# A change to a kernel

A Trainium2 kernel in raw Bass. Each change is traced through the code before it is run; then its result is given, and at the end why.

## The inputs

The reference program's inputs, by name, type and shape:

~~~text
L0_attn_a_hidden_states: float32 [16, 1024, 256]
L0_attn_a_Wq: float32 [256, 256]
L0_attn_a_Wk: float32 [256, 256]
L0_attn_a_Wv: float32 [256, 256]
L0_attn_a_Wb: float32 [256, 4]
L0_attn_a_conv_q_w: float32 [256, 4]
L0_attn_a_conv_k_w: float32 [256, 4]
L0_attn_a_conv_v_w: float32 [256, 4]
L0_attn_a_local_w: float32 [256, 7]
L0_attn_a_mid_w: float32 [256, 25]
L0_attn_a_r_w1: float32 [312, 624]
L0_attn_a_r_b1: float32 [624]
L0_attn_a_r_w2: float32 [624, 16]
L0_attn_a_r_b2: float32 [16]
L0_attn_a_mix_w: float32 [4, 64]
L0_attn_a_onorm_w: float32 [64]
L0_attn_a_Wo: float32 [256, 256]
L0_attn_b_w_qkv: float32 [768, 256]
L0_attn_b_w_out: float32 [256, 256]
L0_ffn_slot_init: float32 [64, 256]
L0_ffn_slot_scale: float32 [64, 1]
L0_ffn_w1: float32 [128, 512]
L0_ffn_b1: float32 [128]
L0_ffn_w2: float32 [64, 128]
L0_ffn_b2: float32 [64]
L0_ffn_gru_wih: float32 [768, 256]
L0_ffn_gru_whh: float32 [768, 256]
L0_ffn_gru_bih: float32 [768]
L0_ffn_gru_bhh: float32 [768]
L0_ffn_wv: float32 [256, 256]
L0_ffn_bv: float32 [256]
L0_ffn_wo: float32 [256, 256]
L0_ffn_bo: float32 [256]
L0_ffn_tau: float32 [1]
~~~

## The kernel

This version passes the check below. Parts that the changes do not touch are left out, as marked.

~~~python
from collections import namedtuple
from contextlib import ExitStack
import numpy as np
import concourse.bass as bass
from concourse import mybir
ALU = mybir.AluOpType
ACT = mybir.ActivationFunctionType
AX = mybir.AxisListType
F32 = mybir.dt.float32
BF16 = mybir.dt.bfloat16
P = 128
SEQS, L, D = 16, 1024, 256
# ... lines 13 to 30 left out
AH, AD = 16, 16
# ... lines 32 to 55 left out
    for here, after in zip(nums, nums[1:] + [None]):
# ... lines 57 to 183 left out
                                     start=(a == 0), stop=(a == HALVES - 1))
                for a in range(HALVES):
                    last = nc.tensor.matmul(ps[0:SLOTS, 4, 0:D], hsT[:, a, :], whhT[:, a, 2 * D:],
                                            start=(a == 0), stop=(a == HALVES - 1))
                last.then_inc(s.pe, 1)
                for c in range(HALVES):
                    for a in range(HALVES):
                        nc.tensor.matmul(ps[:, 5 + c, 0:D], wv[:, a, c * P:(c + 1) * P], woT[:, a, :],
                                         start=(a == 0), stop=(a == HALVES - 1))
                for a in range(HALVES):
                    last = nc.tensor.matmul(ps[0:SLOTS, 7, 0:D], bvb[:, a, :], woT[:, a, :],
                                            start=(a == 0), stop=(a == HALVES - 1))
                last.then_inc(s.pe, 1)
    clear(nc, s)
def norm_statistics(nc, k, s, settle, x, u):
    pair = slice(2 * u, 2 * u + 2)
    for t in (2 * u, 2 * u + 1):
        last = nc.vector.bn_stats(k.stats[:, t, :], x[:, t, :])
    settle(last)
    for t in (2 * u, 2 * u + 1):
        last = nc.vector.bn_aggr(k.mv[:, t, :], k.stats[:, t, :])
    settle(last)
    nc.vector.tensor_scalar(k.vare[:, pair], k.mv[:, pair, 1], EPS, None, ALU.add).then_inc(s.var, 1)
def inverse_deviations(nc, k, s, pool):
    for u in range(T // 2):
        pair = slice(2 * u, 2 * u + 2)
        pool.wait_ge(s.var, u + 1)
        nc.gpsimd.tensor_tensor(k.rstd[:, pair], k.vare[:, pair], k.mhalf[:, 0:2], ALU.pow).then_inc(s.rstd, 1)
def normalise(nc, k, s, dve, x, u):
    dve.wait_ge(s.rstd, u + 1)
    for t in (2 * u, 2 * u + 1):
        nc.vector.tensor_scalar(k.xn[:, t, 0:D], x[:, t, :], k.mv[:, t, 0:1], k.rstd[:, t:t + 1],
                                ALU.subtract, ALU.mult)
def add_and_normalise(nc, k, s, dve, settle, out):
    for u in range(T // 2):
        dve.wait_ge(s.out, u + 1)
        xs = k.x1[:, 2 * u:2 * u + 2, :].rearrange("p t d -> p (t d)")
        settle(nc.vector.tensor_tensor(xs, xs, out(u), ALU.add))
        norm_statistics(nc, k, s, settle, k.x1, u)
        if u:
            normalise(nc, k, s, dve, k.x1, u - 1)
    normalise(nc, k, s, dve, k.x1, T // 2 - 1)
def turn_normed_pe(nc, k, ps, s):
    for n in range(NB):
        for a in range(HALVES):
            for i in range(BANK // P):
                last = nc.tensor.transpose(ps[:, 4 + HALVES * n + a, i * P:(i + 1) * P],
                                           k.xn[:, n * (BANK // P) + i, a * P:(a + 1) * P], k.ident[:])
            last.then_inc(s.xn_turned, 1)
def turn_normed_act(nc, k, ps, s, act):
    for n in range(NB):
        act.wait_ge(s.xn_turned, HALVES * n + 1)
        nc.scalar.activation(k.xnT[:, 0, n * BANK:(n + 1) * BANK], ps[:, 4 + HALVES * n, :], ACT.Copy).then_inc(s.xn0, 1)
def turn_normed_dve(nc, k, ps, s, dve):
    for n in range(NB):
        dve.wait_ge(s.xn_turned, HALVES * n + 2)
        nc.vector.tensor_copy(k.xnT[:, 1, n * BANK:(n + 1) * BANK], ps[:, 4 + HALVES * n + 1, :]).then_inc(s.xn1, 1)
def first_norm(nc, k, s, io):
    with nc.Block() as block:
        @block.scalar
        def _(act):
            act.wait_ge(io.loaded, 16)
            act.wait_ge(io.stored, 16)
            nc.scalar.activation(k.x1[:].rearrange("p t d -> p (t d)"), k.x0[:].rearrange("p t d -> p (t d)"), ACT.Copy)
        @block.vector
        def _(dve):
            settle = chain_of(dve, s.dve)
            dve.wait_ge(io.loaded, 16)
            for u in range(T // 2):
                norm_statistics(nc, k, s, settle, k.x0, u)
                if u:
                    normalise(nc, k, s, dve, k.x0, u - 1)
            normalise(nc, k, s, dve, k.x0, T // 2 - 1)
        @block.gpsimd
        def _(pool):
            inverse_deviations(nc, k, s, pool)
    nc.sync.sem_clear(range(io.loaded.num, io.stored.num + 1))
    clear(nc, s)
def substitution_tensors(m):
    def two_squares(ap):
# ... lines 264 to 270 stand in the diff
        settle(nc.vector.tensor_tensor(product[:, 0:i, 0:i], block_a[:, i:i + 1, 0:i].to_broadcast([P, i, i]),
                                       X[:, 0:i, 0:i].rearrange("p j c -> p c j"), ALU.mult))
        last = nc.vector.tensor_reduce(X[:, i, 0:i], product[:, 0:i, 0:i], AX.X, ALU.add)
        if i < rows[-1]:
            settle(last)
    return last
def project_and_convolve(nc, k, m, rep, pre, A, bounce, ps, s):
    def channel_major(ap):
        return ap.rearrange("p t d -> p (t d)").rearrange("p (a l) -> p a l", a=HALVES)
    vT, acc = channel_major(m.delta_tm), channel_major(m.ev[:])
    sq = [channel_major(m.local_tm), channel_major(m.mid_tm)]
    outs = [m.kT, vT, m.qT]
    AB = 6
    GRAM = (4, 0, 2, 4)
    BETA, SS = slice(0, T * H), (slice(2 * T * H, 3 * T * H), slice(4 * T * H, 5 * T * H))
    with nc.Block() as block:
        @block.gpsimd
        def _(pool):
            nc.gpsimd.memset(pre[:, :, :, 0:3], 0.0).then_inc(s.padded, 1)
            pool.wait_ge(s.padded, 1)
            nc.gpsimd.memset(rep[:, :, 0:PAD + SHIFTS - 1], 0.0).then_inc(s.padded, 1)
            X = substitution_tensors(m)[2]
            pool.wait_ge(s.sums, 1)
            nc.gpsimd.memset(X, 0.0).then_inc(s.unit, 1)
            pool.wait_ge(s.unit, 1)
            nc.gpsimd.memset(X.rearrange("p i j -> p (i j)")[:, 0:CHUNK * CHUNK:CHUNK + 1], 1.0).then_inc(s.unit, 1)
        @block.sync
        def _(sp):
            sp.wait_ge(s.padded, 2)
            sp.wait_ge(s.silu, 2 * HALVES)
            for sh in range(SHIFTS):
                for g in range(P // CG):
                    sp.dma_start(rep[CG * sh:CG * (sh + 1), g::P // CG, PAD + sh:PAD + L],
                                 vT[CG * g:CG * (g + 1), :, 0:L - sh]).then_inc(s.rep, 16)
            sp.wait_ge(s.a, T)
            for b in range(BLOCKS):
                part = slice(CHUNK * b, CHUNK * (b + 1))
                sp.dma_start(bounce[0, b].rearrange("g r c -> r g c"),
                             by_blocks(A, P)[part, :, part]).then_inc(s.blocks_out, 16)
            sp.wait_ge(s.rep, 16 * SHIFTS * (P // CG))
            sp.wait_ge(s.blocks_out, 16 * BLOCKS)
            block_a = substitution_tensors(m)[0]
            sp.wait_ge(s.turned, T)
            sp.dma_start(block_a, bounce[0].rearrange("b g r c -> (b g) r c")).then_inc(s.blocks, 16)
        @block.tensor
        def _(pe):
            def to_token_major(i):
                pe.wait_ge(s.silu, HALVES * (i + 1))
                if i == 0:
                    pe.wait_ge(s.a, 6)
                for u in range(T // 2):
                    if i == 1:
                        pe.wait_ge(s.tm, u + 1)
                    for j in range(2):
                        for a in range(HALVES):
                            last = nc.tensor.transpose(ps[:, u, j * D + a * P:j * D + (a + 1) * P],
                                                       outs[i][:, a, (2 * u + j) * P:(2 * u + j + 1) * P], k.ident[:])
                    last.then_inc(s.turned, 1)
            def sums_of_squares(i):
                for a in range(HALVES):
                    pe.wait_ge(s.squared, HALVES * i + a + 1)
                    for t in range(T):
                        first = SS[i].start + t * H + 2 * a
                        last = nc.tensor.matmul(ps[:, AB, first:first + 2], sq[i][:, a, t * P:(t + 1) * P], k.ones2[:],
                                                start=False, stop=True, skip_group_check=True)
                last.then_inc(s.sums, 1)
            turn_normed_pe(nc, k, ps, s)
            for i, w in enumerate((k.wk, k.wv, k.wq)):
                for a in range(HALVES):
                    for n in range(NB):
                        u = (i * HALVES + a) * NB + n
                        if u < NB:
                            pe.wait_ge(s.xn0, n + 1)
                            pe.wait_ge(s.xn1, n + 1)
                        if u >= 4:
                            pe.wait_ge(s.pre, u - 3)
                        for c in range(HALVES):
                            last = nc.tensor.matmul(ps[:, u % 4, :], w[:, c, a * P:(a + 1) * P],
                                                    k.xnT[:, c, n * BANK:(n + 1) * BANK],
                                                    start=(c == 0), stop=(c == HALVES - 1))
# ... lines 351 to 414 left out
        def _(dve):
# ... lines 416 to 456 left out
            substitute(nc, dve, settle, m, range(1, EARLY_ROWS))
    clear(nc, s)
def long_convolutions(nc, k, m, rep, TT, bounce, ps, s):
# ... lines 460 to 467 left out
    with nc.Block() as block:
# ... lines 469 to 532 left out
        def _(dve):
            settle = chain_of(dve, s.dve)
            substitute(nc, dve, settle, m, range(EARLY_ROWS, CHUNK)).then_inc(s.inverse, 1)
# ... lines 536 to 1062 left out
                for n in range(NB):
                    act.wait_ge(s.h_ps, n + 1)
                    nc.scalar.activation(hT[:, n * BANK:(n + 1) * BANK], ps[:, n, :], ACT.Gelu,
                                         bias=k.hbias[:, 0:1]).then_inc(s.h, 1)
                act.wait_ge(s.shifted, 1)
                nc.scalar.activation(alpha[:].rearrange("p t n -> p (t n)"), alpha[:].rearrange("p t n -> p (t n)"),
                                     ACT.Exp).then_inc(s.exp, 1)
                for n in range(NB):
                    act.wait_ge(s.at_ps, n + 1)
                    nc.scalar.activation(alphaT[:, n * BANK:(n + 1) * BANK], ps[0:SLOTS, 4 + n, :],
                                         ACT.Copy).then_inc(s.alphat, 1)
                act.wait_ge(s.rz_in, 1)
                nc.scalar.activation(rz[:], rz[:], ACT.Tanh, scale=0.5).then_inc(s.rz, 1)
                act.wait_ge(s.n_in, 1)
                nc.scalar.activation(new[:], new[:], ACT.Tanh).then_inc(s.n, 1)
            @block.vector
            def _(dve):
                settle = chain_of(dve, s.dve)
                turn_normed_dve(nc, k, ps, s, dve)
                dve.wait_ge(s.logits, 1)
                settle(nc.vector.tensor_tensor(lg[:], ps[:, 2, :].rearrange("p (t n) -> p t n", t=T),
                                               k.b2[:].unsqueeze(1).to_broadcast([P, T, SLOTS]), ALU.add))
                settle(nc.vector.tensor_scalar(lg[:], lg[:], k.invtau[:, 0:1], None, ALU.mult))
                for t in range(T):
                    last = nc.vector.max(top[:, t, :], lg[:, t, :])
                settle(last)
                nc.vector.tensor_tensor(alpha[:], lg[:], top[:, :, 0:1].to_broadcast([P, T, SLOTS]),
                                        ALU.subtract).then_inc(s.shifted, 1)
                for t in range(T):
                    last = nc.vector.match_replace(left[:, t, :], top[:, t, :], lg[:, t, :], NEG)
                settle(last)
                settle(nc.vector.tensor_tensor(left[:], left[:], lg[:], ALU.not_equal))
                dve.wait_ge(s.exp, 1)
                settle(nc.vector.tensor_tensor(alpha[:], alpha[:], left[:], ALU.mult))
                settle(nc.vector.tensor_reduce(total[:], alpha[:], AX.X, ALU.add))
                settle(nc.vector.reciprocal(total[:], total[:]))
                nc.vector.tensor_tensor(alpha[:], alpha[:], bc(total[:], SLOTS), ALU.mult).then_inc(s.alpha, 1)
                dve.wait_ge(s.gathered, 1)
                settle(nc.vector.tensor_scalar(wsum[:], ps[0:SLOTS, 3, D:D + 1], 1e-8, None, ALU.add))
                settle(nc.vector.reciprocal(wsum[:], wsum[:]))
                nc.vector.tensor_scalar(gi[:], ps[0:SLOTS, 3, 0:D], wsum[:, 0:1], None, ALU.mult).then_inc(s.gi, 1)
                dve.wait_ge(s.git_ps, 1)
                nc.vector.tensor_copy(giT[:].rearrange("p a n -> p (a n)"), ps[:, 6, 0:HALVES * SLOTS]).then_inc(s.git, 1)
                dve.wait_ge(s.gates, 1)
                nc.vector.tensor_tensor(rz[:], ps[0:SLOTS, 0, :], k.grz[:], ALU.add).then_inc(s.rz_in, 1)
                dve.wait_ge(s.rz, 1)
                settle(nc.vector.tensor_scalar(rz[:], rz[:], 0.5, 0.5, ALU.mult, ALU.add))
                settle(nc.vector.tensor_tensor(mem[:], rz[:, 0:D], k.hn[:], ALU.mult))
                settle(nc.vector.tensor_tensor(mem[:], mem[:], k.bihn[:], ALU.add))
                dve.wait_ge(s.gates, 2)
                nc.vector.tensor_tensor(new[:], ps[0:SLOTS, 1, 0:D], mem[:], ALU.add).then_inc(s.n_in, 1)
                dve.wait_ge(s.n, 1)
                settle(nc.vector.tensor_tensor(mem[:], k.hs[:], new[:], ALU.subtract))
                settle(nc.vector.tensor_tensor(mem[:], mem[:], rz[:, D:2 * D], ALU.mult))
                nc.vector.tensor_tensor(mem[:], mem[:], new[:], ALU.add).then_inc(s.mem, 1)
                dve.wait_ge(s.memt_ps, 1)
                nc.vector.tensor_copy(memT[:].rearrange("p a n -> p (a n)"), ps[:, 6, 0:HALVES * SLOTS]).then_inc(s.memt, 1)
                dve.wait_ge(s.values_ps, 1)
                nc.vector.tensor_tensor(values[:], ps[0:SLOTS, 7, 0:D], k.bvo[:], ALU.add).then_inc(s.values, 1)
                if store is None:
                    add_and_normalise(nc, k, s, dve, settle, lambda u: ps[:, u, :])
                else:
                    for u in range(T // 2):
                        dve.wait_ge(s.out, u + 1)
                        xs = k.x1[:, 2 * u:2 * u + 2, :].rearrange("p t d -> p (t d)")
                        nc.vector.tensor_tensor(xs, xs, ps[:, u, :], ALU.add).then_inc(s.x_out, 1)
            if store is None:
                @block.gpsimd
                def _(pool):
                    inverse_deviations(nc, k, s, pool)
            else:
                @block.sync
                def _(sp):
                    sp.dma_start(k.x0[:], load).then_inc(io.loaded, 16)
                    sp.wait_ge(s.x_out, T // 2)
                    sp.dma_start(store, k.x1[:]).then_inc(io.stored, 16)
    clear(nc, s)
GH = 4
AG = AH // GH
NBUF = 3
# ... lines 1143 to 1149 stand in the diff
def softmax_attention(nc, k, ps, s, stacked):
    with ExitStack() as tmp:
        def sb(name, shape, dt=F32):
            return tmp.enter_context(nc.sbuf_tensor(name, shape, dt))
        qs = sb("sa_qs", [P, NBUF, GH, L], BF16)
        ks = sb("sa_ks", [P, NBUF, GH, L], BF16)
        va = sb("sa_va", [P, T, AH, AD + 1])
        nm = sb("sa_nm", [P, 2, T, GH, 2])
        otm = sb("sa_otm", [P, T, D])
        rec = sb("sa_rec", [P, BANK // P, GH])
        osb = sb("sa_o", [P, BANK])
        mr = sb("sa_mr", [GH, BANK])
        mp = sb("sa_mp", [GH, 2, 3, L], BF16)
        with ExitStack() as early:
            parts = [early.enter_context(nc.sbuf_tensor(f"sa_parts{i}", [P, 3, HALVES, L], BF16)) for i in range(2)]
            pt = early.enter_context(nc.sbuf_tensor("sa_pt", [P, 2, GH, BANK], F32))
            rest = pt[:].rearrange("p b j l -> p (b j) l")
            pe_use, dve_use = [0], [0]
            def take(pe):
                if pe_use[0] >= RING:
                    pe.wait_ge(s.ring_free, pe_use[0] - RING + 1)
                pe_use[0] += 1
                return ps[:, (pe_use[0] - 1) % RING, :]
            def give(dve):
                dve_use[0] += 1
                dve.wait_ge(s.ring_ready, dve_use[0])
                return ps[:, (dve_use[0] - 1) % RING, :]
            def max_pe(pe, g, first, n):
                if first == 0:
                    pe.wait_ge(stacked[g], 16 * 2 * NCOMB * 2)
                    if g == 0:
                        pe.wait_ge(s.rest, 2 * HALVES * NB)
                for t, j, c in PIECES[first:first + n]:
                    bank = take(pe)
                    w = min(BANK, (t + 1) * P - c * BANK)
                    diagonal = c == t * P // BANK
                    last = nc.tensor.matmul(bank[:, 0:w], qs[0:NCOMB * AD, g % NBUF, j, t * P:(t + 1) * P],
                                            ks[0:NCOMB * AD, g % NBUF, j, c * BANK:c * BANK + w],
                                            start=True, stop=not diagonal, skip_group_check=True)
                    if diagonal:
                        last = nc.tensor.matmul(bank[:, w - P:w], k.identb[:, 0:P], k.causal[:], start=False,
                                                stop=True, skip_group_check=True)
                    last.then_inc(s.ring_ready, 1)
            def max_dve(dve, g, first, n):
                for t, j, c in PIECES[first:first + n]:
                    bank = give(dve)
                    w = min(BANK, (t + 1) * P - c * BANK)
                    nc.vector.tensor_reduce(nm[:, g % 2, t, j, c:c + 1], bank[:, 0:w], AX.X, ALU.max,
                                            negate=True).then_inc(s.ring_free, 1)
            def turn_max_pe(pe, g):
                pe.wait_ge(s.nm, g + 1)
                for n in range(NB):
                    bank = take(pe)
                    for i in range(BANK // P):
                        last = nc.tensor.transpose(bank[0:GH, i * P:(i + 1) * P],
                                                   nm[:, g % 2, n * (BANK // P) + i, :, 0], k.ident[:])
                    last.then_inc(s.ring_ready, 1)
            def turn_max_dve(dve, settle, g):
                late = nm[:, g % 2, BANK // P:T]
                dve.wait_ge(s.ring_free, dve_use[0])
                nc.vector.tensor_tensor(late[:, :, :, 0], late[:, :, :, 0], late[:, :, :, 1], ALU.min)\
                    .then_inc(s.nm, 1)
                if g >= 2:
                    dve.wait_ge(s.m_rows, 16 * 3 * (g - 1))
                for n in range(NB):
                    bank = give(dve)
                    cols = slice(n * BANK, (n + 1) * BANK)
                    settle(nc.vector.tensor_copy(mp[:, g % 2, 0, cols], bank[0:GH, :]))
                    nc.vector.tensor_tensor(mr[:], bank[0:GH, :], mp[:, g % 2, 0, cols], ALU.subtract)\
                        .then_inc(s.ring_free, 1)
                    dve.wait_ge(s.ring_free, dve_use[0])
# ... lines 1221 to 1236 stand in the diff
                    last = nc.tensor.matmul(ps[:, RING + j, off:BANK], ks[0:QROWS, g % NBUF, j, kt * P:(kt + 1) * P],
                                            qs[0:QROWS, g % NBUF, j, n * BANK + off:(n + 1) * BANK],
                                            start=True, stop=not diagonal, skip_group_check=True)
                    if diagonal:
                        last = nc.tensor.matmul(ps[:, RING + j, off:off + P], k.identb[:, 0:P], k.causalT[:],
                                                start=False, stop=True, skip_group_check=True)
                    last.then_inc(s.scores, 1)
            def sums_pe(pe, g, st):
                n, kt = STEPS[st]
                off = max(0, kt * P - n * BANK)
                if kt == 0 and g * NB + n:
                    pe.wait_ge(s.o_out, g * NB + n)
                pe.wait_ge(s.exp, (g * len(STEPS) + st + 1) * GH)
                for j in range(GH):
                    head = (j % 2) * (AH // 2) + 2 * g + j // 2
                    last = nc.tensor.matmul(ps[2 * AD * j:2 * AD * j + AD + 1, 7, off:BANK], va[:, kt, head, :],
                                            pt[:, st % 2, j, off:BANK], start=(kt == 0),
                                            stop=(kt == (n + 1) * (BANK // P) - 1), skip_group_check=True)
                last.then_inc(s.sums, 1)
            def turn_sums_pe(pe, g, n):
                pe.wait_ge(s.o_out, g * NB + n + 1)
                bank = take(pe)
                for i in range(BANK // P):
                    last = nc.tensor.transpose(bank[:, i * P:(i + 1) * P], osb[:, i * P:(i + 1) * P], k.ident[:])
                last.then_inc(s.ring_ready, 1)
            def sums_dve(dve, g, n):
                dve.wait_ge(s.sums, g * len(STEPS) + (n + 1) * (BANK // P) + n * (BANK // P))
                nc.vector.tensor_copy(osb[:], ps[:, 7, :]).then_inc(s.o_out, 1)
            def turn_sums_dve(dve, settle, g, n):
                bank = give(dve).rearrange("p (i j c) -> p i j c", i=BANK // P, j=GH)
                settle(nc.vector.reciprocal(rec[:], bank[:, :, :, AD]))
                view = otm[:].rearrange("p t (a h d) -> p t a h d", a=HALVES, h=AH // 2)
                for hl in range(2):
                    last = nc.vector.tensor_tensor(view[:, n * (BANK // P):(n + 1) * (BANK // P), :, 2 * g + hl, :],
                                                   bank[:, :, 2 * hl:2 * hl + 2, 0:AD],
                                                   bc(rec[:, :, 2 * hl:2 * hl + 2], AD), ALU.mult)
                last.then_inc(s.ring_free, 1)
            with nc.Block() as block:
                @block.gpsimd
                def _(pool):
                    for u in range(2 * HALVES * NB):
                        i, a, n = u // (HALVES * NB), u // NB % HALVES, u % NB
                        cols = slice(n * BANK, (n + 1) * BANK)
                        pool.wait_ge(s.second, u + 1)
                        nc.gpsimd.tensor_tensor(parts[i][:, 2, a, cols], rest[:, u, :], parts[i][:, 1, a, cols],
                                                ALU.subtract).then_inc(s.third, 1)
                    pool.wait_ge(s.third, 2 * HALVES * NB)
                    nc.gpsimd.memset(va[:, :, :, AD:AD + 1], 1.0).then_inc(s.const, 1)
                    pool.wait_ge(s.const, 1)
                    nc.gpsimd.memset(ks[NCOMB * AD:QROWS], 1.0).then_inc(s.const, 1)
                @block.tensor
                def _(pe):
                    turn_normed_pe(nc, k, ps, s)
                    for u in range(2 * HALVES * NB):
                        i, a, n = u // (HALVES * NB), u // NB % HALVES, u % NB
                        if u < NB:
                            pe.wait_ge(s.xn0, n + 1)
                            pe.wait_ge(s.xn1, n + 1)
                        if u >= 4:
                            pe.wait_ge(s.rest, u - 3)
                        for c in range(HALVES):
                            last = nc.tensor.matmul(ps[:, u % 4, :], k.wqkvT[:, c, i * D + a * P:i * D + (a + 1) * P],
                                                    k.xnT[:, c, n * BANK:(n + 1) * BANK],
                                                    start=(c == 0), stop=(c == HALVES - 1))
                        last.then_inc(s.qk_ps, 1)
                    for t in range(T):
                        for c in range(HALVES):
                            last = nc.tensor.matmul(ps[:, 4 + t // 2, (t % 2) * D:(t % 2 + 1) * D],
                                                    k.xnT[:, c, t * P:(t + 1) * P], k.wqkvT[:, c, 2 * D:3 * D],
                                                    start=(t % 2 == 0 and c == 0), stop=(c == HALVES - 1),
                                                    skip_group_check=True)
                        if t % 2:
                            last.then_inc(s.v_ps, 1)
                    max_pe(pe, 0, 0, len(PIECES))
# ... lines 1311 to 1328 stand in the diff
                    def part(u, which):
                        i, a, n = u // (HALVES * NB), u // NB % HALVES, u % NB
                        return parts[i][:, which, a, n * BANK:(n + 1) * BANK]
                    turn_normed_act(nc, k, ps, s, act)
                    for u in range(2 * HALVES * NB + 1):
                        if u < 2 * HALVES * NB:
                            act.wait_ge(s.qk_ps, u + 1)
                            nc.scalar.activation(part(u, 0), ps[:, u % 4, :], ACT.Copy).then_inc(s.first, 1)
                        if u:
                            act.wait_ge(s.rest, u)
                            nc.scalar.activation(part(u - 1, 1), rest[:, u - 1, :], ACT.Copy).then_inc(s.second, 1)
                    for u in range(T // 2):
                        act.wait_ge(s.v_ps, u + 1)
                        nc.scalar.activation(va[:, 2 * u:2 * u + 2, :, 0:AD],
                                             ps[:, 4 + u, :].rearrange("p (t h d) -> p t h d", t=2, h=AH),
                                             ACT.Copy).then_inc(s.v_out, 1)
                    act.wait_ge(s.third, 2 * HALVES * NB)
                    for g in range(AG):
                        for st, (n, kt) in enumerate(STEPS):
                            off = max(0, kt * P - n * BANK)
                            gs = g * len(STEPS) + st
                            if gs >= 2:
                                act.wait_ge(s.sums, gs - 1)
                            for j in range(GH):
                                act.wait_ge(s.scores, gs * GH + j + 1)
                                nc.scalar.activation(pt[:, st % 2, j, off:BANK], ps[:, RING + j, off:BANK], ACT.Exp,
                                                     scale=RATIO).then_inc(s.exp, 1)
                @block.vector
                def _(dve):
                    settle = chain_of(dve, s.dve)
                    turn_normed_dve(nc, k, ps, s, dve)
                    for u in range(2 * HALVES * NB):
                        i, a, n = u // (HALVES * NB), u // NB % HALVES, u % NB
                        dve.wait_ge(s.first, u + 1)
                        nc.vector.tensor_tensor(rest[:, u, :], ps[:, u % 4, :],
                                                parts[i][:, 0, a, n * BANK:(n + 1) * BANK], ALU.subtract).then_inc(s.rest, 1)
                    max_dve(dve, 0, 0, len(PIECES))
                    turn_max_dve(dve, settle, 0)
                    for g in range(AG):
# ... lines 1368 to 1383 stand in the diff
                def _(sp):
                    def stack(g):
                        if g >= NBUF:
                            sp.wait_ge(s.scores, (g - NBUF + 1) * len(STEPS) * GH)
                        for i, (dst, src, order) in enumerate(((qs, parts[0], Q_PARTS), (ks, parts[1], K_PARTS))):
                            if g == 0:
                                sp.wait_ge(s.third, (i + 1) * HALVES * NB)
                            for c in range(NCOMB):
                                for hl in range(2):
                                    sp.dma_start(dst[AD * c:AD * (c + 1), g % NBUF, 2 * hl:2 * hl + 2, :],
                                                 src[AD * (2 * g + hl):AD * (2 * g + hl + 1), order[c], :, :])\
                                        .then_inc(stacked[g], 16)
                    def rows(g):
                        sp.wait_ge(s.m_parts, NB * (g + 1))
                        for c in range(3):
                            sp.dma_start(qs[NCOMB * AD + c:NCOMB * AD + c + 1, g % NBUF, :, :],
                                         mp[:, g % 2, c, :]).then_inc(s.m_rows, 16)
                    for g in range(NBUF):
                        stack(g)
                    rows(0)
                    rows(1)
                    for g in range(NBUF, AG):
                        stack(g)
                    for g in range(2, AG):
                        rows(g)
        oT = sb("sa_ot", [P, HALVES, L])
        with nc.Block() as block:
            @block.tensor
            def _(pe):
                for n in range(NB):
                    for a in range(HALVES):
                        for i in range(BANK // P):
                            last = nc.tensor.transpose(ps[:, HALVES * n + a, i * P:(i + 1) * P],
                                                       otm[:, n * (BANK // P) + i, a * P:(a + 1) * P], k.ident[:])
                        last.then_inc(s.turned, 1)
                for t in range(T):
                    n = t // (BANK // P)
                    pe.wait_ge(s.ot0, n + 1)
                    pe.wait_ge(s.ot1, n + 1)
                    for a in range(HALVES):
                        last = nc.tensor.matmul(ps[:, 4 + t // 2, (t % 2) * D:(t % 2 + 1) * D], oT[:, a, t * P:(t + 1) * P],
                                                k.woutT[:, a, :], start=(t % 2 == 0 and a == 0), stop=(a == HALVES - 1),
                                                skip_group_check=True)
                    if t % 2:
                        last.then_inc(s.out, 1)
            @block.scalar
            def _(act):
                for n in range(NB):
                    act.wait_ge(s.turned, HALVES * n + 1)
                    nc.scalar.activation(oT[:, 0, n * BANK:(n + 1) * BANK], ps[:, HALVES * n, :], ACT.Copy).then_inc(s.ot0, 1)
            @block.vector
            def _(dve):
                settle = chain_of(dve, s.out_dve)
                for n in range(NB):
                    dve.wait_ge(s.turned, HALVES * n + 2)
                    nc.vector.tensor_copy(oT[:, 1, n * BANK:(n + 1) * BANK], ps[:, HALVES * n + 1, :]).then_inc(s.ot1, 1)
                add_and_normalise(nc, k, s, dve, settle, lambda u: ps[:, 4 + u, :])
            @block.gpsimd
            def _(pool):
                inverse_deviations(nc, k, s, pool)
        nc.sync.sem_clear(range(stacked[0].num, stacked[-1].num + 1))
        clear(nc, s)
COMMON = "dve var rstd xn_turned xn0 xn1"
SEMS = {
    "io": "loaded stored",
    "ln": "",
    "su": "loaded all_in const prepared hs pe back",
    "pc": "padded proj pre conv silu beta tanh turned tm squared sums ss gram a blocks_out blocks unit rep",
    "lc": "conv evac turned tm zeroed rnorm inverse inverse_out inverse_in",
    "dr": "zeroed products square summed d_products d_square d_summed at_ps at5 at6 y5_ps z x_ps x10 t01 t23 y6_ps y6 t_ps t6 kq attn ks r u_ps u s_ps state o o_out",
    "ro": "feats ft_ps ft h1_ps h1 logits shifted exp",
    "mi": "part mixed weighted scale_in scale square sq_free normed turned ot0 ot1 out",
    "ff": "h_ps h logits shifted exp alpha gathered at_ps alphat gi git_ps git gates rz_in rz n_in n mem memt_ps memt "
          "values_ps values out x_out",
    "sa": "const first second third rest qk_ps v_ps v_out ring_ready ring_free nm m_parts m_rows scores exp sums o_out "
          "turned ot0 ot1 out out_dve",
}
def sequence(nc, k, ps, s, stacked, bounce, store, load):
    with ExitStack() as first:
        def sf(name, shape):
            return first.enter_context(nc.sbuf_tensor(name, shape, F32))
# ... lines 1465 to 1488 left out
def build(nc, w, y):
    with ExitStack() as ctx:
# ... lines 1491 to 1515 left out
        stacked = [ctx.enter_context(nc.semaphore(f"sa_stacked{g}")) for g in range(AG)]
# ... lines 1517 to 1578 left out
~~~

## The check

Each version is built for the chip and then run in the instruction-level simulator with its race detector on. The run must end, and the outputs must be finite and agree with the reference within bounds. A version can fail by a data race, a semaphore race, a deadlock, NaN or inf, wrong values, a read of memory that it has not written, or a refusal by the build. The simulator fills memory that was never written with NaN and refuses most reads of bytes that still belong to an earlier tile.

## Change 1, to the kernel above

~~~diff
--- before.py
+++ after.py
@@ -264,7 +264,7 @@
         flat = ap.rearrange("p t d -> p (t d)").rearrange("p (s i j) -> p s i j", i=CHUNK, j=CHUNK)
         return flat[:, 0], flat[:, 1]
     return two_squares(m.delta_tm) + two_squares(m.local_tm)
-EARLY_ROWS = 16
+EARLY_ROWS = 10
 def substitute(nc, dve, settle, m, rows):
     block_a, product, X, _ = substitution_tensors(m)
     for i in rows:
@@ -1143,7 +1143,8 @@
 RING = 3
 STEPS = [(n, kt) for n in range(NB) for kt in range((n + 1) * (BANK // P))]
 PIECES = [(t, j, c) for t in range(T) for j in range(GH) for c in range(-(-(t + 1) * P // BANK))]
-PER_STEP = len(PIECES) // len(STEPS)
+PER_STEP = 6
+TURN_STEP = len(PIECES) // PER_STEP
 Q_PARTS = (0, 0, 1, 0, 2, 1)
 K_PARTS = (0, 1, 0, 2, 0, 1)
 RATIO = float(AD) ** -0.5
@@ -1221,16 +1222,16 @@
                     settle(nc.vector.tensor_copy(mp[:, g % 2, 1, cols], mr[:]))
                     nc.vector.tensor_tensor(mp[:, g % 2, 2, cols], mr[:], mp[:, g % 2, 1, cols], ALU.subtract)\
                         .then_inc(s.m_parts, 1)
-            def scores_pe(pe, g, st):
+            def scores_pe(pe, g, st, heads):
                 n, kt = STEPS[st]
-                if st == 0:
+                if st == 0 and heads[0] == 0:
                     pe.wait_ge(s.m_rows, 16 * 3 * (g + 1))
                     if g == 0:
                         pe.wait_ge(s.const, 2)
                         pe.wait_ge(s.v_out, T // 2)
                 off = max(0, kt * P - n * BANK)
                 unit = (g * len(STEPS) + st) * GH
-                for j in range(GH):
+                for j in heads:
                     if unit:
                         pe.wait_ge(s.exp, unit - GH + j + 1)
                     diagonal = kt * P >= n * BANK
@@ -1311,18 +1312,24 @@
                     turn_max_pe(pe, 0)
                     for g in range(AG):
                         for st in range(len(STEPS)):
-                            scores_pe(pe, g, st)
+                            ahead = g + 1 < AG and st < TURN_STEP
+                            scores_pe(pe, g, st, (0, 1))
+                            if ahead:
+                                max_pe(pe, g + 1, st * PER_STEP, 2)
+                            scores_pe(pe, g, st, (2, 3))
+                            if ahead:
+                                max_pe(pe, g + 1, st * PER_STEP + 2, 2)
                             if st:
                                 sums_pe(pe, g, st - 1)
-                            if g + 1 < AG:
-                                max_pe(pe, g + 1, st * PER_STEP, PER_STEP)
+                            if ahead:
+                                max_pe(pe, g + 1, st * PER_STEP + 4, PER_STEP - 4)
                             if g and st == 1:
                                 turn_sums_pe(pe, g - 1, 1)
                             if st == BANK // P + 1:
                                 turn_sums_pe(pe, g, 0)
+                            if g + 1 < AG and st == TURN_STEP:
+                                turn_max_pe(pe, g + 1)
                         sums_pe(pe, g, len(STEPS) - 1)
-                        if g + 1 < AG:
-                            turn_max_pe(pe, g + 1)
                     turn_sums_pe(pe, AG - 1, 1)
                 @block.scalar
                 def _(act):
@@ -1368,16 +1375,16 @@
                         for st in range(len(STEPS)):
                             if g and st == 0:
                                 sums_dve(dve, g - 1, 1)
+                            if g + 1 < AG and st < TURN_STEP:
+                                max_dve(dve, g + 1, st * PER_STEP, PER_STEP)
                             if st == BANK // P:
                                 sums_dve(dve, g, 0)
-                            if g + 1 < AG:
-                                max_dve(dve, g + 1, st * PER_STEP, PER_STEP)
                             if g and st == 1:
                                 turn_sums_dve(dve, settle, g - 1, 1)
                             if st == BANK // P + 1:
                                 turn_sums_dve(dve, settle, g, 0)
-                        if g + 1 < AG:
-                            turn_max_dve(dve, settle, g + 1)
+                            if g + 1 < AG and st == TURN_STEP:
+                                turn_max_dve(dve, settle, g + 1)
                     sums_dve(dve, AG - 1, 1)
                     turn_sums_dve(dve, settle, AG - 1, 1)
                 @block.sync
~~~

### Trace

1. The hunks in order:
- `EARLY_ROWS` 16 → 10 moves the split of `substitute` rows between two blocks (X, `product`, `block_a`).
- `PER_STEP` becomes 6, and `TURN_STEP = len(PIECES) // PER_STEP` is new.
- `scores_pe` takes `heads`; the `m_rows`/`const`/`v_out` waits run only when `heads[0] == 0`.
- The PE loop interleaves score heads (banks 3 to 6) with `max_pe` pieces (ring banks 0 to 2), and `turn_max_pe` moves to `st == TURN_STEP`.
- The DVE loop puts `max_dve` before `sums_dve(g, 0)`, and `turn_max_dve` moves to `st == TURN_STEP`.

2. Row split. `flat` holds T*D = 2048 elements as two CHUNK squares, so CHUNK = 32. The first block runs rows 1 to 9, the second rows 10 to 31.
- Row i reads X rows 0 to i-1. Is row 9 complete before row 10 reads it? Inside a call, `if i < rows[-1]: settle(last)` leaves the last row unsettled. The first call ends its DVE program, then the Block closes and `clear(nc, s)` follows, so the boundary that separated row 15 from 16 now separates row 9 from 10.
- Rows 10 to 15 of X are now written in the second block, and `.then_inc(s.inverse, 1)` sits on row 31, after all of them.
- The `product` extent there is still bounded by i = 31, so no new bytes are touched.
- Readers of X in lines 469 to 532 are left out; the printed signal for a finished X is `s.inverse`.

3. Piece counts. NB = 2, BANK//P = 4, so STEPS has 4 + 8 = 12. PIECES: t 0 to 3 give 16, t 4 to 7 give 32, in all 48. TURN_STEP = 48 // 6 = 8.
- PE step 0 issues pieces 0-1, 2-3, 4-5; step 4 issues 24-25, 26-27, 28-29; step 7 issues 42-43, 44-45, 46-47. DVE covers `st * 6` through +5 for st 0 to 7. Every piece occurs once, and `first == 0` occurs once per group, so the `stacked[g]` wait remains.

4. Do takes and gives match in order? PE per group: six pieces per step, then at st 1 the turned sums of g-1, at st 5 those of (g, 0), at st 8 the two banks of `turn_max_pe`. DVE: six pieces, `turn_sums_dve` at st 1 and 5, `turn_max_dve` at st 8. The order is identical, including g = 3, where only the turned sums remain. Each use adds one to `ring_free`, so `pe_use - RING + 1` still identifies the bank's previous use.

5. Can the ring of three deadlock at st 4? PE issues four pieces before `sums_pe(g, 3)`, so piece four needs DVE to release a bank.
- DVE now starts with `max_dve`, so it releases them. `sums_pe(g, 3)` waits for exp (12g + 4)*4; ACT for step 3 needs only `sums >= 12g + 2`, issued by PE st 2.
- PE then issues the last two pieces, DVE finishes all six, and `sums_dve(g, 0)` waits for `sums >= 12g + 4`, already issued. It increments `o_out` to 2g + 1.
- At PE st 5, `sums_pe(g, 4)` has kt = 0 and waits for `o_out >= 2g + 1`, met by that. The four pieces ahead of it need only DVE's st 5 `max_dve`, which follows `sums_dve`. No cycle appears.

6. Group entry. DVE at st 0 runs `sums_dve(g-1, 1)`, waiting for `sums >= 12g`. PE issued `sums_pe(g-1, 11)` at the end of the previous group, ahead of any ring use of this group. `sums_pe(g, 0)` at st 1 waits for `o_out >= 2g`, which DVE posts before its first piece. `turn_sums_pe(g-1, 1)` waits for the same value. This closes.

7. Is `osb` overwritten early? `sums_dve(g, 0)` at st 4 follows `turn_sums_dve(g-1, 1)` at st 1, whose `give` waited for the transposes reading `osb`. `sums_dve(g, 1)`, in the next group, follows the st 5 turn. Ordered both ways.

8. Split heads. Heads 2 and 3 skip the step-0 waits, but PE passed them for heads 0 and 1 earlier in the same program. Their WAR wait stays per head: at unit 48, j = 2 waits for `exp >= 47`, the previous head 2 on bank 5. The last `exp` this needs is of the previous step, whose ACT side needs sums issued two PE steps earlier. The interleaved max matmuls write banks 0 to 2, so by the Trainium skill's PSUM page their `first_mm` clears no bits in banks 3 to 6. ACT reads banks 3 to 6 and DVE banks 0 to 2 and 7, so no new shared bank arises.

9. Earlier turn. PE at st 8 does `sums_pe(7)` and then waits for `nm >= g + 2`. DVE at st 8 has consumed all 48 pieces, waits for its own `ring_free`, and posts `nm`. It then takes the two banks PE turns. The `nm` parity half was last read by `turn_max_pe(g-1)`, whose banks DVE had received. Elements with c = 1 for t < 4 are never written, and the turn reads only index 0.

10. Does the earlier turn make the `m_rows` wait ambiguous? `turn_max_dve(2)` at g = 1, st 8 waits for 48 to reuse `mp[:, 0]`. Increments of `rows(1)` adding to the count while `rows(0)` was partial would make it so, and the Trainium skill's DMA page warns of exactly that with shared semaphores. But DVE has already passed `sums_dve(1, 0)` at st 4; those sums follow scores of group 1, which waited for `m_rows >= 96`. Both sets had landed. The same holds for g = 3 with 144. In the other direction, `rows(g+1)` cannot start before `turn_max_dve(g+1)`, after PE passed its 48(g+1) wait.

11. `qs` rows. `rows(1)` and `rows(2)` write buffers 1 and 2 while earlier groups score other buffers; max matmuls read only partitions 0:96. `rows(3)` writes buffer 0 after SP's `stack(3)` waited for `scores >= 48`. That wait precedes `rows(2)` in the queue, yet group 0's scores do not depend on `rows(2)`, so SP moves on.

12. Weighing: no operand shape or allocation changes, and ring order, deadlock, and parity all close. The riskiest new access is the early write of `mp[:, g % 2]`, closed by `sums_dve(g, 0)` at st 4 preceding it. The unseen readers of X carry the remaining doubt. The forecast is that the version passes.

Verdict before the run: it passes the check (chance of passing: 89 in 100).

### Result

The version passed the check.

## Why change 1 passed

A near version deadlocked:

~~~text
DeadlockException: Deadlock detected!
simulate(): machine quiescent with 52 timeline(s) still parked — deadlock:
  core 0 I-3137: parked on SemWait { wait: SyncWait { sync_type: semaphore, id: 225, ant_name: Some("sa_ring_free"), wait_mode: sem_ge_imm, wait_value: Some(75), wait_reg: None }, receive_overhead_ns: 29 }
  core 0 I-4310: parked on SemWait { wait: SyncWait { sync_type: semaphore, id: 231, ant_name: Some("sa_sums"), wait_mode: sem_ge_imm, wait_value: Some(4), wait_reg: None }, receive_overhead_ns: 4 }
  core 0 I-4881: parked on SemWait { wait: SyncWait { sync_type: semaphore, id: 231, ant_name: Some("sa_sums"), wait_mode: sem_ge_imm, wait_v
~~~

From that version to this one:

~~~diff
--- before.py
+++ after.py
@@ -1376,8 +1376,8 @@
                             if g and st == 0:
                                 sums_dve(dve, g - 1, 1)
+                            if g + 1 < AG and st < TURN_STEP:
+                                max_dve(dve, g + 1, st * PER_STEP, PER_STEP)
                             if st == BANK // P:
                                 sums_dve(dve, g, 0)
-                            if g + 1 < AG and st < TURN_STEP:
-                                max_dve(dve, g + 1, st * PER_STEP, PER_STEP)
                             if g and st == 1:
                                 turn_sums_dve(dve, settle, g - 1, 1)
~~~

The place easiest to break is step 4 of a group. There PE issues four `max_pe` pieces before `sums_pe(g, st - 1)`, and the ring has three banks (`RING = 3`). The fourth take therefore needs DVE to have released the first of those pieces' banks.

DVE releases it because `max_dve(dve, g + 1, st * PER_STEP, PER_STEP)` now stands ahead of `sums_dve(dve, g, 0)`. That call waits for `sums` at 12g + 4, which only `sums_pe(g, 3)` supplies.

The near version had these two calls the other way round, and its message fits in numbers. At g = 0, 48 pieces, 2 turn banks and 4 × 6 pieces make 74 ring uses before step 4. The fourth take of step 4 finds `pe_use[0]` at 77, so it waits for 77 - 3 + 1 = 75: the printed `sa_ring_free` 75. DVE waits for `sums` at 4. PE cannot reach the `sums_pe` that gives 4, and DVE cannot reach the `max_dve` that gives 75.

The printed `sa_sums` 4 suits DVE, and also ACT at `gs` = 5, which waits for `gs - 1`. Which of I-4310 and I-4881 is DVE is not printed. The rule, that each engine meets its waits in program order, comes from the code and the message. A chip run of either version is not run.

The trace in hindsight. The forecast was right. Step 5 decided it: it found that piece four needs a bank from DVE before `sums_pe(g, 3)`, and that `max_dve` coming first supplies it. The near version's 75 and 4 confirm this count. Step 12 names the early `mp` write as the riskiest access; the near run shows the place that did break when two calls were swapped to be the ring at step 4. Step 2 rested on left-out lines for the readers of X, and the pass settles that doubt for the simulator only.

To carry over. When a producer's work on a small bank ring is interleaved ahead of another increment, count the takes that precede that increment, and check that the consumer releases those banks before it waits on the increment.
